# A change to a kernel

A Trainium2 kernel in raw Bass. Each change is traced through the code before it is run; then its result is given, and at the end why.

## The inputs

The reference program's inputs, by name, type and shape:

~~~text
x: float32 [2, 1024, 256]
ctx_512: float32 [2, 77, 128]
g_xattn: float32 [2]
g_ffn: float32 [2]
L0_xattn_Wq: float32 [256, 256]
L0_xattn_bq: float32 [256]
L0_xattn_Wk: float32 [128, 256]
L0_xattn_bk: float32 [256]
L0_xattn_Wv: float32 [128, 256]
L0_xattn_bv: float32 [256]
L0_ffn_w1: float32 [256, 1024]
L0_ffn_b1: float32 [1024]
L0_ffn_w2: float32 [1024, 256]
L0_ffn_b2: float32 [256]
L1_xattn_Wq: float32 [256, 256]
L1_xattn_bq: float32 [256]
L1_xattn_Wk: float32 [128, 256]
L1_xattn_bk: float32 [256]
L1_xattn_Wv: float32 [128, 256]
L1_xattn_bv: float32 [256]
L1_xattn_Wo: float32 [256, 256]
L1_xattn_bo: float32 [256]
L1_ffn_wg: float32 [256, 8]
L1_ffn_w1: float32 [8, 256, 1024]
L1_ffn_b1: float32 [8, 1024]
L1_ffn_w2: float32 [8, 1024, 256]
L1_ffn_b2: float32 [8, 256]
~~~

## The kernel

This version passes the check below. Parts that the changes do not touch are left out, as marked.

~~~python
from contextlib import ExitStack
import concourse.bass as bass
from concourse import mybir
F32 = mybir.dt.float32
F32R = mybir.dt.float32r
BF16 = mybir.dt.bfloat16
I32 = mybir.dt.int32
U32 = mybir.dt.uint32
ALU = mybir.AluOpType
ACT = mybir.ActivationFunctionType
AX_X = mybir.AxisListType.X
P = 128
# ... lines 13 to 21 left out
PIECES = [(0, 4), (4, 4), (8, 4), (12, 2), (14, 2)]
APPLY_AT, TURN_AT, COLUMNS_AT = {7: 0, 11: 1, 15: 2}, {8: 0, 12: 1, 16: 2}, {9: 0, 13: 1}
LAG, LAG_B = 3, 4
def bcast(ap, shape):
    return ap.to_broadcast(shape)
def flamingo_gated_two_layers(nc, x, ctx_512, g_xattn, g_ffn,
                              Wq0, bq0, Wk0, bk0, Wv0, bv0, w1_0, b1_0, w2_0, b2_0,
                              Wq1, bq1, Wk1, bk1, Wv1, bv1, Wo1, bo1, wg, w1, b1, w2, b2, out):
    B, S, D = x.shape
    KEYS, CD = ctx_512.shape[1:]
    FF = w1_0.shape[1]
    NE = wg.shape[1]
    TOK = B * S
    NT = TOK // P
    NC = NT // 4
    KD = D // P
    PAIRS = FF // (2 * P)
# ... lines 39 to 44 stand in the diff
    NB_PAIRS = NC * PAIRS
    RING = 2 * PAIRS
    BLOCKS = [(0, 0, 2), (0, 2, 2)] + [(e, 0, 4) for e in range(1, NE - 1)] + [(NE - 1, 0, 2), (NE - 1, 2, 2)]
    INPUTS = [(0, 0, 2), (0, 2, 2)] + [(e, 0, 4) for e in range(1, NE)]
# ... lines 49 to 56 left out
    with ExitStack() as ctx:
        def sb(name, shape, dt=F32):
            return ctx.enter_context(nc.sbuf_tensor(name, shape, dt))
        def sem(name):
            return ctx.enter_context(nc.semaphore(name))
        xr = sb("residual", [P, NT, D])
        w_hi = sb("w_hi", [P, RING, 2, 2, 256], F32R)
        w_lo = sb("w_lo", [P, RING, 2, 2, 256], F32R)
        w_raw = sb("w_raw", [P, 2, 2, 2, 256])
# ... lines 66 to 70 left out
        tmp = sb("tmp", [P, 8192])
        kv = sb("kv", [P, NE * D])
        Vblk = sb("Vblk", [P, KJ, 4, P + HH])
        wq_hi = sb("wq_hi", [P, KD, D], F32R)
        wq_lo = sb("wq_lo", [P, KD, D], F32R)
        wo = sb("wo", [P, KD, D])
        wg_raw = sb("wg_raw", [P, KD, NE])
        wg_hi = sb("wg_hi", [P, KD, NE], F32R)
        wg_lo = sb("wg_lo", [P, KD, NE], F32R)
        b2_bc = sb("b2_bc", [P, D])
        bo_bc = sb("bo_bc", [P, D])
        NBR = 4 + 8 + 8 * NE + 6
        biasT = sb("biasT", [P, NBR])
        ident = sb("ident", [P, P])
        tri = sb("tri", [P, P], BF16)
        tri_up = sb("tri_up", [P, P], BF16)
        ones_bf = sb("ones_bf", [P, P], BF16)
        gates = sb("gates", [P, 4])
        tg = sb("tg", [P, 4])
        minus_half = sb("minus_half", [P, 4])
        small = sb("small", [P, 32])
        soft = sb("soft", [P, 2, 3, 4])
        nmaxC = sb("nmaxC", [P, 2, HEADS])
        st = sb("st", [P, 2, 4, 6])
        mv = sb("mv", [P, NS, 4, 2])
        ve = sb("ve", [P, NS, 4])
        rstd = sb("rstd", [P, NS, 4])
        shift_by = sb("shift_by", [P, 4, 4])
        slot_gate = sb("slot_gate", [P, SLOT_TILES])
        src_idx = sb("src_idx", [P, SLOT_TILES], I32)
        dst_idx = sb("dst_idx", [P, SLOT_TILES], I32)
        PS = ctx.enter_context(nc.psum_tensor("PS", [P, 8, 512], F32))
        BK0, BQ0, B1_0, B1 = 0, 2, 4, 12
        BQ1, BK1, BV1 = B1 + 8 * NE, B1 + 8 * NE + 2, B1 + 8 * NE + 4
# ... lines 105 to 114 left out
        def take(late, *shape):
            n = 1
            for s in shape:
                n *= s
            a = next(a for a in room if a % 2048 == (1024 if late else 0) and room[a] >= n)
            v = view(a + 1024 - room[a], *shape)
            room[a] -= n
            return v
        wqT = take(0, KD, D)
        wq0_sb = take(0, KD, D)
        KT0 = take(0, KD, 2 * KEYS)
        wk0_sb = take(0, D)
        wv0_sb = take(0, D)
        bias_rows0 = take(0, P)
        ctx_sb = take(0, 2, P)
# ... lines 130 to 149 stand in the diff
        kB = view(2048, 2, 2, 512)
        g0B = view(4096, 2, 2, 512)
        hB = view(6144, 2, 2, 512)
        eC = view(0, 2, HEADS, KEYS)
        eT = view(2464, 2 * KJ, P)
        qT = view(4096, KD, 512)
        conc = view(6080, 2, D)
        concT = view(6592, 2, KD, P)
        yC = view(7104, 2, D)
# ... lines 159 to 194 left out
        spare = Vblk[:, :, :, :].rearrange("p j a n -> p (j a n)")
        onehotA = spare[:, 0:1024].rearrange("p (q n) -> p q n", q=32)
        maskf, posall = [spare[:, a:a + 256].rearrange("p (e k t) -> p e k t", e=NE, k=2) for a in (1024, 1280)]
        gleft = spare[:, 1536:1568].rearrange("p (k t) -> p k t", k=2)
# ... lines 199 to 204 stand in the diff
        yD = view(2048, 2, 4, D)
        tD = view(4096, 4, D)
# ... lines 207 to 215 stand in the diff
        def turned_bank(r):
            if r in (NR - 2, NR - 1):
                return PS[:, 4 + r - NR, :].rearrange("p (k n) -> p k n", k=KD)
            return T
        def logit_columns_bank(c):
            return T[0:NE, 0, :] if c < 3 else PS[0:NE, 4, 256 * (c - 3):256 * (c - 2)]
        def logit_rows_bank(c):
            return LG if c < 3 else PS[:, 7, 288 + 16 * (c - 3):304 + 16 * (c - 3)].rearrange("p (t e) -> p t e", t=2)
        slot_sums = PS[:, 7, 0:96]
        LG = PS[:, 1, 0:4 * NE].rearrange("p (t e) -> p t e", t=4)
# ... lines 226 to 233 stand in the diff
        raw_loaded = [sem(f"raw_loaded{s}") for s in range(2)]
        consts_made = sem("consts_made")
# ... lines 236 to 238 left out
        setup_psum = sem("setup_psum")
        ctx_copied = sem("ctx_copied")
        wqT_copied = sem("wqT_copied")
# ... lines 242 to 247 stand in the diff
        vblk_zeroed = sem("vblk_zeroed")
        bo_psum = sem("bo_psum")
        bo_ready = sem("bo_ready")
        keys_placed = sem("keys_placed")
        late_split = sem("late_split")
        tanh_ready = sem("tanh_ready")
        w_hi_ready = sem("w_hi_ready")
        w_lo_ready = sem("w_lo_ready")
# ... lines 256 to 261 left out
        xlo_ready = sem("xlo_ready")
        a_scores = sem("a_scores")
# ... lines 264 to 270 left out
        shift_ready = sem("shift_ready")
        bias_split = sem("bias_split")
        knot_ready = sem("knot_ready")
        gelu_ready = sem("gelu_ready")
# ... lines 275 to 277 left out
        quant_ready = sem("quant_ready")
        hhi_ready = sem("hhi_ready")
# ... lines 280 to 287 stand in the diff
        q_copied = sem("q_copied")
        c_scores = sem("c_scores")
# ... lines 290 to 342 left out
        def round_used(eng, r):
            s, c = ROUNDS[r] if r < NR else (4, 0)
            if s == 0:
                eng.wait_ge(a_scores, c + 1)
# ... lines 347 to 354 left out
        def step_of(G):
            n, p = divmod(G, PAIRS)
            e, first, count = BLOCKS[n]
            r = NR + (n if e == 0 else e + 1)
            return e, p, first, count, r
        INPUT_AT = [None, 1] + [PAIRS * (e + 1) - 2 for e in range(1, NE)]
        def sums_in_front(n):
            banks = {b for b in (0, 1) if BLOCKS[n][1] <= 2 * b < BLOCKS[n][1] + BLOCKS[n][2]}
# ... lines 363 to 373 stand in the diff
                sp.dma_start(xr[:, 4 * c:4 * c + 4, :], xf[:, 4 * c:4 * c + 4, :]).then_inc(x_loaded[c], 16)
            def for_v0(dst, src):
                sp.dma_start(dst, src).then_inc(v0_loaded, 16)
# ... lines 377 to 387 stand in the diff
            for_v0(gates[:, 0:2], g_xattn.partition_broadcast(P))
# ... lines 389 to 395 stand in the diff
                later(bias_rows[at_row - 4:at_row - 2, :], rows(src))
            for row in (0, 32):
                later(b1_rows[row:row + 8, :], rows(b1_0))
            load_x(3)
            def load_unit(u):
                p = u % PAIRS
                a, b = (w1_0, w2_0) if u < PAIRS else (w1[u // PAIRS - 1], w2[u // PAIRS - 1])
                if u >= 2:
                    sp.wait_ge(w_hi_ready, u - 1)
                    sp.wait_ge(w_lo_ready, u - 1)
                dst = w_raw[:, u % 2, :, :, :]
# ... lines 407 to 412 left out
            def save(d):
                r = round_of(3, d)
                i, n = tiles_of(r)
                sp.wait_ge(x3_ready, i + n)
                sp.dma_start(out_tiles[:, i:i + n, :], xr[:, i:i + n, :]).then_inc(out_init, 16)
                sp.wait_ge(xn_ready, r + 1)
                sp.dma_start(normed_tiles[:, i:i + n, :], xn[:, r % 2, 0:n, :]).then_inc(xn_saved[r % 2], 16)
            load_unit(0)
            load_unit(1)
            for dst, src in ((wq1_raw, Wq1), (wg_raw[:, :, :], wg)):
                sp.dma_start(dst, src.rearrange("(k p) e -> p k e", p=P)).then_inc(query_loaded, 16)
            for dst, src in ((wo[:, :, :], Wo1.rearrange("(k p) e -> p k e", p=P)),
# ... lines 425 to 430 stand in the diff
            load_unit(2 * PAIRS + 1)
# ... lines 432 to 435 left out
            sp.wait_ge(c_scores, 3 * NT)
            sp.dma_start(b2e_bc, b2.rearrange("e d -> (e d)").partition_broadcast(P)
# ... lines 438 to 443 left out
        def _(pool):
            def link(ins, n=[0]):
                n[0] += 1
                ins.then_inc(pool_chain, 1)
                pool.wait_ge(pool_chain, n[0])
            pool.memset(minus_half[:, :], -0.5).then_inc(consts_made, 1)
            link(pool.memset(ident[:, :], 0.0))
            pool.affine_select(out=ident[:, :], in_=ident[:, :], compare_op=ALU.not_equal, fill=1.0,
                               base=0, pattern=[[-1, P]], channel_multiplier=1).then_inc(consts_made, 1)
            link(pool.memset(ones_row, 1.0))
            link(pool.memset(headmask, 1.0))
            link(pool.affine_select(out=headmask, in_=headmask, compare_op=ALU.is_ge, fill=0.0,
                                    base=0, pattern=[[-HD, HH]], channel_multiplier=1))
            pool.affine_select(out=headmask, in_=headmask, compare_op=ALU.is_ge, fill=0.0,
                               base=HD - 1, pattern=[[HD, HH]], channel_multiplier=-1).then_inc(consts_made, 1)
            link(pool.memset(rowmask, 1.0))
            link(pool.affine_select(out=rowmask, in_=rowmask, compare_op=ALU.is_ge, fill=0.0,
                                    base=0, pattern=[[P, KJ], [-KEYS, HH]], channel_multiplier=1))
            pool.affine_select(out=rowmask, in_=rowmask, compare_op=ALU.is_ge, fill=0.0,
                               base=KEYS - 1, pattern=[[-P, KJ], [KEYS, HH]],
# ... lines 464 to 472 left out
            def power(r):
                pool.wait_ge(var_ready, r + 1)
# ... lines 475 to 486 stand in the diff
            power(1)
# ... lines 488 to 500 stand in the diff
            pool.wait_ge(hT_used, NB_PAIRS)
# ... lines 502 to 518 left out
            def gather(i):
# ... lines 520 to 524 left out
                e, first, count = INPUTS[i]
# ... lines 526 to 550 left out
        def _(act):
            def link(ins, n=[0]):
                n[0] += 1
                ins.then_inc(act_chain, 1)
                act.wait_ge(act_chain, n[0])
            def x_hi(r):
# ... lines 557 to 560 left out
                act.activation(xT_hi[:, r % 2, :, 0:n], turned_bank(r)[:, :, 0:n], ACT.Copy).then_inc(xhi_ready, 1)
            def x_copy(r):
                act.wait_ge(tr_ready, r + 1)
                if r >= 2:
                    round_used(act, r - 2)
# ... lines 566 to 594 stand in the diff
                    act.wait_ge(a_tr, c)
                for i in range(4):
# ... lines 597 to 608 stand in the diff
                for h in range(2):
                    ins = act.activation(parbk[:, h, :], biasT[:, BK1:BK1 + KD], ACT.Copy, scale=par[:, h:h + 1])
                link(ins)
                for m in range(KD):
                    for h in range(2):
# ... lines 614 to 629 stand in the diff
                    x_copy(c + 1)
                else:
# ... lines 632 to 652 stand in the diff
                    act.wait_ge(x2_ready, r - NC - 2)
                for i in range(4):
                    ins = act.activation(xn[:, r % 2, i, :], xr[:, 4 * c + i, :], ACT.Identity,
                                         bias=shift_by[:, r % 4, i:i + 1], scale=rstd[:, r % NS, i:i + 1])
                ins.then_inc(xn_ready, 1)
# ... lines 658 to 663 left out
            def copy_queries(c):
                act.wait_ge(q_ready, c + 1)
                for m in range(KD):
# ... lines 667 to 673 stand in the diff
                if g < NB_PAIRS:
# ... lines 675 to 679 left out
                    act.activation(kB[:, g % 2, :, :], kB[:, g % 2, :, :], ACT.Gelu,
# ... lines 681 to 688 stand in the diff
                    k = g - 1
# ... lines 690 to 692 left out
                    act.activation(hT_hi[:, k % 4, :, :], hB[:, k % 2, :, :].bitcast(I32), ACT.Copy,
                                   scale=2.0 ** -8).then_inc(hhi_ready, 1)
# ... lines 695 to 699 left out
            def copy_logits(c):
# ... lines 701 to 704 left out
                act.activation(lgT[0:NE, 0:n], logit_columns_bank(c)[:, 0:n], ACT.Copy).then_inc(lgT_copied, 1)
            for t in range(NT + 2):
                if 1 <= t <= NT:
# ... lines 708 to 711 left out
                    act.activation(eT[:, 0:4, :], AT0.rearrange("p (j n) -> p j n", j=4),
                                   ACT.Copy).then_inc(c_copA, 1)
                    act.wait_ge(c_trB, s + 1)
                    act.activation(eT[:, 4:8, :], AT1.rearrange("p (j n) -> p j n", j=4),
                                   ACT.Copy).then_inc(c_copB, 1)
                    act.wait_ge(c_trA, 2 * s + 2)
                    n = HK - (KJ - 1) * P
                    act.activation(eT[0:n, 8:10, :], AT0[0:n, 0:2 * P].rearrange("p (j n) -> p j n", j=2),
                                   ACT.Copy).then_inc(c_copA, 1)
# ... lines 721 to 729 left out
                if t >= 2:
                    s = t - 2
                    act.wait_ge(c_ctr, s + 1)
                    act.activation(concT[:, s % 2, :, :], AT1[:, 0:256].rearrange("p (k n) -> p k n", k=2),
                                   ACT.Copy).then_inc(c_ctcopied, 1)
# ... lines 735 to 760 left out
            for G in range(NG):
# ... lines 762 to 765 left out
                for f in range(2):
                    col = B1 + 8 * e + 2 * p + f
                    act.activation(gD[:, G % 2, f, 0:P * n], H[:, G % 2, f, 0:P * n], ACT.Gelu,
                                   bias=biasT[:, col:col + 1]).then_inc(e_gelu, 1)
# ... lines 770 to 775 left out
        def _(dve):
# ... lines 777 to 781 left out
            def link(ins):
                dve.wait_ge(dve_chain, mark(ins))
            def stats(r):
# ... lines 785 to 788 left out
                first, n = tiles_of(r)
# ... lines 790 to 797 left out
            def apply(r):
                dve.wait_ge(rstd_ready, r + 1)
                if r >= 2:
                    dve.wait_ge(tr_ready, r - 1)
                if saves_before(r):
                    dve.wait_ge(xn_saved[r % 2], 16 * saves_before(r))
                first, n = tiles_of(r)
                for i in range(n):
                    ins = dve.tensor_scalar(xn[:, r % 2, i, :], xr[:, first + i, :],
                                            mv[:, r % NS, i, 0:1], rstd[:, r % NS, i:i + 1],
                                            ALU.subtract, ALU.mult)
                ins.then_inc(xn_ready, 1)
            def x_lo(r):
                dve.wait_ge(xhi_ready, r - NC + 1)
                n = P * tiles_of(r)[1]
                dve.tensor_tensor(xT_lo[:, r % 2, :, 0:n], turned_bank(r)[:, :, 0:n], xT_hi[:, r % 2, :, 0:n].bitcast(F32),
                                  ALU.subtract).then_inc(xlo_ready, 1)
# ... lines 815 to 817 left out
            link(dve.memset(bias_hl.bitcast(F32), 0.0))
# ... lines 819 to 829 stand in the diff
                dve.tensor_copy(bias_hl[0:8, :], b1_rows[0:8, :])
                link(dve.tensor_copy(bias_hi[32:40, :], b1_rows[32:40, :]))
                dve.tensor_tensor(bias_hl[32:40, :], b1_rows[32:40, :], bias_hi[32:40, :].bitcast(F32),
                                  ALU.subtract).then_inc(bias_split, 1)
            def split_queries():
                dve.wait_ge(query_loaded, 32)
                dve.tensor_copy(wq_hi[:, :, :], wq1_raw)
                link(dve.tensor_copy(wg_hi[:, :, :], wg_raw[:, :, :]))
                dve.tensor_tensor(wq_lo[:, :, :], wq1_raw, wq_hi[:, :, :].bitcast(F32), ALU.subtract)
                dve.tensor_tensor(wg_lo[:, :, :], wg_raw[:, :, :], wg_hi[:, :, :].bitcast(F32),
                                  ALU.subtract).then_inc(late_split, 1)
            def output_units():
                dve.wait_ge(late_loaded, 48)
                dve.tensor_scalar(b2_bc[:, :], b2_bc[:, :], 256.0, None, ALU.mult).then_inc(late_split, 1)
                dve.tensor_scalar(tg_unit, tg[:, 2:3], 2.0 ** -8, None, ALU.mult).then_inc(late_split, 1)
            def shifts(r, n):
                dve.wait_ge(rstd_ready, r + n)
                here = slice(r % 4, r % 4 + n)
                at = slice(r % NS, r % NS + n)
                dve.scalar_tensor_tensor(out=shift_by[:, here, :], in0=mv[:, at, :, 0], scalar=-1.0,
                                         in1=rstd[:, at, :], op0=ALU.mult, op1=ALU.mult).then_inc(shift_ready, 1)
# ... lines 851 to 858 left out
            for c in range(NC):
                dve.wait_ge(a_scores, c + 1)
                if c >= 2:
                    dve.wait_ge(a_exp, 4 * (c - 1))
                dve.tensor_reduce(soft[:, c % 2, 0, :], SA[c % 2], AX_X, ALU.max, negate=True).then_inc(a_max, 1)
# ... lines 864 to 868 left out
                if c + 2 <= NC:
# ... lines 870 to 881 stand in the diff
                dve.wait_ge(grid_ready, g + 1)
# ... lines 883 to 890 left out
            def interpolate(g):
                k = kB[:, g % 2, :, :]
                dve.wait_ge(gelu_ready, 2 * (g + 1))
                dve.tensor_tensor(k, k, g0B[:, g % 2, :, :], ALU.subtract).then_inc(rise_ready, 1)
# ... lines 895 to 904 left out
            def low_half(g):
# ... lines 906 to 908 left out
                dve.scalar_tensor_tensor(out=hT_lo[:, g % 4, :, :], in0=hB[:, g % 2, :, :].bitcast(I32),
                                         scalar=2.0 ** -8, in1=hT_hi[:, g % 4, :, :].bitcast(F32),
                                         op0=ALU.mult, op1=ALU.subtract).then_inc(hlo_ready, 1)
# ... lines 912 to 922 left out
            def shift(t):
# ... lines 924 to 934 left out
                dve.tensor_tensor(eC[:, t % 2, 0:12, :].rearrange("p (b h) k -> p b h k", b=2), big,
                                  bcast(mx[:, 0:12].rearrange("p (b h) -> p b h", b=2).unsqueeze(3),
                                        [P, 2, 6, KEYS]), ALU.add).then_inc(c_shift, 1)
# ... lines 938 to 970 left out
            def normalise(s):
# ... lines 972 to 977 left out
                dve.tensor_tensor(conc[:, s % 2, :].rearrange("p (m h d) -> p m h d", m=2, h=HH),
                                  pv[:, :, 0:P].rearrange("p m (h d) -> p m h d", h=HH),
                                  bcast(rc.unsqueeze(3), [P, 2, HH, HD]), ALU.mult).then_inc(c_conc, 1)
            def heads_residual(s):
                dve.wait_ge(c_wo, s + 1)
                y = yC[:, s % 2, :]
                dve.tensor_tensor(y, AT1[:, 256:512], bo_bc[:, :], ALU.add).then_inc(c_wofree, 1)
# ... lines 985 to 987 left out
            def take_logits(c):
                dve.wait_ge(lg_ready, c + 1)
                first, n = PIECES[c]
                dve.tensor_copy(logits[:, first:first + n, :], logit_rows_bank(c)[:, 0:n, :]).then_inc(lg_copied, 1)
            def top_two(c):
                first, n = PIECES[c]
# ... lines 994 to 1040 left out
            def last_stats(r):
                first, n = tiles_of(r)
                dve.wait_ge(rstd_ready, r - NS + 1)
                for i in range(n):
                    if i == n - 1:
                        heads_residual(first + i)
                    dve.wait_ge(x3_ready, first + i + 1)
# ... lines 1048 to 1065 left out
            dve.tensor_tensor(elog, logits, bcast(top[:, :, 0:1], [P, NT, NE]), ALU.subtract).then_inc(rt_in, 1)
# ... lines 1067 to 1086 left out
            dve.tensor_tensor(onehotA, bcast(al.unsqueeze(2), [P, 32, 32]),
                              bcast(iota_a.unsqueeze(1), [P, 32, 32]), ALU.is_equal).then_inc(rt_tile, 1)
# ... lines 1089 to 1122 left out
            def split_hidden(G):
# ... lines 1124 to 1129 left out
                dve.tensor_tensor(hT_lo[:, k % 4, :, 0:n], gD[:, G % 2, :, 0:n],
                                  hT_hi[:, k % 4, :, 0:n].bitcast(F32), ALU.subtract).then_inc(hlo_ready, 1)
            def low_parts(u):
                dve.wait_ge(w_hi_ready, u + 1)
                dve.tensor_tensor(w_lo[:, u % RING, :, :, :].rearrange("p a b c -> p (a b c)"),
                                  w_raw[:, u % 2, :, :, :].rearrange("p a b c -> p (a b c)"),
                                  w_hi[:, u % RING, :, :, :].rearrange("p a b c -> p (a b c)").bitcast(F32),
                                  ALU.subtract).then_inc(w_lo_ready, 1)
# ... lines 1138 to 1151 left out
            def block_done(n):
                e, first, count = BLOCKS[n]
# ... lines 1154 to 1181 left out
        def _(pe):
# ... lines 1183 to 1187 left out
            def transpose_x(r):
                if r < NR:
                    pe.wait_ge(xn_ready, r + 1)
                if turned_bank(r) is T:
                    T_free()
                else:
                    pe.wait_ge(c_shift, 2 * NT)
                turned[0] += 1
                for i in range(tiles_of(r)[1]):
                    if r >= NR:
                        e = r - NR
                        pe.wait_ge(gathered[e % 2][i], 16 * sum(1 for q in range(e % 2, e + 1, 2) if INPUTS[q][2] > i))
                    for k in range(KD):
                        ins = pe.transpose(turned_bank(r)[:, k, P * i:P * i + P], xn[:, r % 2, i, P * k:P * k + P], ident[:, :])
                    if r == NR and i < 1:
                        keep_warm(3, 3)
                ins.then_inc(tr_ready, 1)
# ... lines 1205 to 1207 left out
            def T_free():
                if turned[0]:
                    pe.wait_ge(xlo_ready, turned[0])
                if queries[0]:
                    pe.wait_ge(q_copied, KD * queries[0])
                if logit_chunks[0]:
                    pe.wait_ge(lgT_copied, logit_chunks[0])
                if logit_rows[0]:
                    pe.wait_ge(lg_copied, logit_rows[0])
            def keep_warm(bank, n):
                for _ in range(n):
                    pe.matmul(PS[:, bank, :].rearrange("p (a b) -> p a b", a=4), ones_bf[:, :],
# ... lines 1220 to 1229 stand in the diff
                                       ident[:, :])
# ... lines 1231 to 1260 stand in the diff
                        ins = pe.matmul(SA[c % 2][:, i, :], (xT_even, xT_odd)[c % 2][:, k, P * i:P * i + P],
                                        KW[:, k, b, :], start=False, stop=(i == 3 and k == KD - 1), skip_group_check=True)
                ins.then_inc(a_scores, 1)
            def attend_turn(c):
                pe.wait_ge(a_exp, 4 * (c + 1))
                if c == 1:
                    pe.wait_ge(keys_placed, 4)
                for i in range(4):
                    ins = pe.transpose(ATA[c % 2][0:KEYS, P * i:P * i + P], eA[:, i, :], ident[:, :])
                ins.then_inc(a_tr, 1)
            def attend_values(c):
                pe.wait_ge(a_trcopied, c + 1)
                if c == 0:
                    pe.wait_ge(v0_copied, 1)
                else:
                    pe.wait_ge(x1_ready, 4 * c)
                for i in range(4):
# ... lines 1278 to 1319 stand in the diff
                e, p = step_of(g - NB_PAIRS)[0:2]
                return (e + 1) * PAIRS + p
            def hidden(g):
                if g < NB_PAIRS:
                    r, first, n = NC + g // PAIRS, 0, 4
                else:
                    _, _, first, n, r = step_of(g - NB_PAIRS)
                    first -= INPUTS[r - NR][1]
                u = unit_of(g)
                pe.wait_ge(xlo_ready, r + 1)
# ... lines 1330 to 1338 stand in the diff
                    pe.wait_ge(bias_split, 1)
                    pe.wait_ge(pick_ready, 1)
                for f in range(2):
                    if g < NB_PAIRS:
                        pe.matmul(H[:, g % 2, f, :].rearrange("p (a b) -> p a b", a=4),
                                  bias_hl, bcast(pick_row[:, 2 * (g % PAIRS) + f, :].unsqueeze(1), [P, 4, P]),
# ... lines 1345 to 1350 left out
            def project(g):
# ... lines 1352 to 1360 left out
                for i in range(tile, tile + count):
                    for f in range(2):
# ... lines 1363 to 1365 left out
                        first = p == 0 and f == 0 and (i % 2 == 0 or alone)
# ... lines 1367 to 1380 left out
            def scores(t, i):
# ... lines 1382 to 1386 left out
                for pair in score_set(i):
                    m, strip = divmod(pair, 4)
                    rows = slice(32 * strip, 32 * strip + 32)
                    bank, slot = divmod(pair, 3)
# ... lines 1391 to 1395 left out
            for g in range(NB_PAIRS + LAG_B):
# ... lines 1397 to 1405 left out
                if g < NB_PAIRS:
# ... lines 1407 to 1412 stand in the diff
                    pe.wait_ge(x1_ready, NT)
                    keep_warm(6, 14)
# ... lines 1415 to 1453 left out
            for t in range(1, NT + 2):
# ... lines 1455 to 1493 left out
                if 1 <= t <= NT:
# ... lines 1495 to 1500 stand in the diff
                            pe.wait_ge(c_copB, s + 1)
# ... lines 1502 to 1505 left out
                        m, j = divmod(jj, KJ)
                        n = min(P, HK - j * P)
                        ins = pe.matmul(pv[:, m, :], eT[0:n, q, :], Vblk[0:n, j, 2 * b + m, :],
# ... lines 1509 to 1589 left out
~~~

## The check

Each version is built for the chip and then run in the instruction-level simulator with its race detector on. The run must end, and the outputs must be finite and agree with the reference within bounds. A version can fail by a data race, a semaphore race, a deadlock, NaN or inf, wrong values, a read of memory that it has not written, or a refusal by the build. The simulator fills memory that was never written with NaN and refuses most reads of bytes that still belong to an earlier tile. The race detector takes semaphore waits and drains, with what follows from them, as order. Queue order serves between TensorE's matmuls and transposes, except in the row-tile case below; on another engine it does not order a compute instruction's write after an earlier compute instruction's read, whatever the distance. It also counts as data races, when nothing orders them, two engines on one PSUM bank and 32-partition quadrant, reads included; two matmuls from different row tiles of one tiling mode into one bank and quadrant; and two Pool instructions in which different Q7 cores both read or both write the same 16 partitions, the cores being counted from each operand's start partition. A wait on an engine's compute instruction covers its earlier compute instructions. Most reads of SBUF or PSUM bytes last written under another tensor's name are refused, padding included.

## Change 1, to the kernel above

~~~diff
--- before.py
+++ after.py
@@ -39,6 +39,7 @@
     HEADS, HD = 16, D // 16
     HH = HEADS // KD
     HK = HH * KEYS
+    KP = KEYS + 1
     KJ = -(-HK // P)
     CAP = 2 * TOK // NE
     SLOT_TILES = NE * CAP // P
@@ -130,20 +131,20 @@
         bias_rows = take(0, P)
         b1_rows = take(0, P)
         wq1_raw = take(0, KD, D)
-        wk1_sb = take(0, D)
         headmask = take(0, HH)
         rowmask = take(0, KJ, HH)
         par = take(0, 2)
         parbk = take(0, 2, KD)
+        wk1_sb = take(0, D)
         eAT = take(1, 512)
         V0 = take(1, 2, D)
-        ctx_rep = take(1, 2, 3, KEYS)
+        ctxT = take(0, 2, KEYS)
+        V1 = take(1, 2, D)
         eA = take(1, 4, KEYS)
         KW = take(1, KD, 2, KEYS)
         wv1_sb = take(1, D)
         bv0_row = take(1, D)
         ones_row = take(1, P)
-        bqk_row = take(1, 2, KEYS)
         bo_row = take(0, D)
         xT_odd = take(1, KD, 512)
         aB = view(0, 2, 2, 512)
@@ -199,6 +200,9 @@
         gate_bf = spare[:, 1568:1616].bitcast(BF16).rearrange("p (a k t) -> p a k t", a=3, k=2)
         b2e_bc = kv[:, 0:NE * D].rearrange("p (e d) -> p e d", e=NE)
         tg_unit = small[:, 19:20]
+        ones_hl, bq_pad = w_hi[0:33, 7, 0, 0, 0:P], w_hi[0:33, 7, 0, 1, 0:2 * KP]
+        bq_pad = bq_pad.rearrange("p (b k) -> p b k", b=2)
+        bq_hl = bq_pad[:, :, 0:KEYS]
         pick_row = w_hi[:, 5, :, :, :].rearrange("p a b c -> p (a b c)").rearrange("p (r n) -> p r n", n=P)
         bias_hl, bias_hi = w_hi[:, 6, 0, 0, 0:P], w_hi[:, 6, 0, 1, 0:P]
         gD = view(0, 2, 2, 512)
@@ -207,9 +211,9 @@
         T = PS[:, 0:2, :]
         H = PS[:, 2:6, :].rearrange("p (s f) n -> p s f n", s=2)
         O = PS[:, 6:8, :].rearrange("p b (t d) -> p (b t) d", d=D)
-        SA = [PS[:, 2 + 2 * i, 0:4 * KEYS].rearrange("p (t n) -> p t n", t=4) for i in range(2)]
+        SA_pad = [PS[:, 2 + 2 * i, 0:4 * KP].rearrange("p (t n) -> p t n", t=4) for i in range(2)]
+        SA = [s[:, :, 0:KEYS] for s in SA_pad]
         ATA = [PS[:, 3 + 2 * i, :] for i in range(2)]
-        VALUES = [PS[:, bank, :] for bank in (3, 2, 5, 4, 3)]
         SC = PS[:, 2:5, :]
         AT0, AT1, PV = PS[:, 5, :], PS[:, 6, :], PS[:, 7, 0:2 * (P + HH)]
         O_last = PS[:, 1:2, 0:D]
@@ -226,8 +230,10 @@
         def score_set(i):
             return [pair for pair in (i, 3 + i, 6 + i) if pair < HEADS // 2]
         x_loaded = [sem(f"x_loaded{c}") for c in range(NC)]
-        first_loaded = sem("first_loaded")
+        ctx_loaded = sem("ctx_loaded")
+        wq0_loaded = sem("wq0_loaded")
         v0_loaded = sem("v0_loaded")
+        v1_loaded = sem("v1_loaded")
         query_loaded = sem("query_loaded")
         setup_loaded = sem("setup_loaded")
         late_loaded = sem("late_loaded")
@@ -242,6 +248,11 @@
         kt_copied = sem("kt_copied")
         kw_copied = sem("kw_copied")
         v0_copied = sem("v0_copied")
+        v1_psum = sem("v1_psum")
+        v1_copied = sem("v1_copied")
+        v1_placed = sem("v1_placed")
+        bq_ready = sem("bq_ready")
+        ones_ready = sem("ones_ready")
         bias_copied = sem("bias_copied")
         par_ready = sem("par_ready")
         pick_ready = sem("pick_ready")
@@ -280,8 +291,6 @@
         hlo_ready = sem("hlo_ready")
         hT_used = sem("hT_used")
         half_done = sem("half_done")
-        val_psum = sem("val_psum")
-        val_copied = sem("val_copied")
         o_free = sem("o_free")
         x2_ready = sem("x2_ready")
         q_ready = sem("q_ready")
@@ -363,11 +372,10 @@
             return max([m + 1 for m in range(n)
                         if banks & {b for b in (0, 1) if BLOCKS[m][1] <= 2 * b < BLOCKS[m][1] + BLOCKS[m][2]}], default=0)
         block = ctx.enter_context(nc.Block())
-        N_FIRST, N_V0, N_LATER = 5, 4, 9
+        N_CTX, N_V0, N_LATER = 4, 4, 8
+        PLACES = [(j, h) for j in range(KJ) for h in range(HH) if KEYS * h < min(P * (j + 1), HK) and KEYS * (h + 1) > P * j]
         @block.sync
         def _(sp):
-            def first(dst, src):
-                sp.dma_start(dst, src).then_inc(first_loaded, 16)
             def later(dst, src):
                 sp.dma_start(dst, src).then_inc(setup_loaded, 16)
             def load_x(c):
@@ -377,11 +385,7 @@
             def rows(src):
                 return src.rearrange("(r p) -> r p", p=P)
             load_x(0)
-            first(ctx_sb[0:KEYS, :, :], ctx_512.rearrange("b k d -> k b d"))
-            first(wk0_sb, Wk0)
-            first(wq0_sb, Wq0.rearrange("(k p) e -> p k e", p=P))
-            first(bias_rows0[BK0:BK0 + 2, :], rows(bk0))
-            first(bias_rows0[BQ0:BQ0 + 2, :], rows(bq0))
+            sp.dma_start(wv1_sb, Wv1).then_inc(v1_loaded, 16)
             load_x(1)
             for_v0(wv0_sb, Wv0)
             for_v0(bv0_row[0:1, :], bv0.rearrange("(r p) -> r p", r=1))
@@ -389,7 +393,6 @@
             for_v0(gates[:, 2:4], g_ffn.partition_broadcast(P))
             load_x(2)
             later(wk1_sb, Wk1)
-            later(wv1_sb, Wv1)
             later(bias_rows[B1_0 - 4:B1_0 + 4, :], rows(b1_0))
             later(bias_rows[B1 - 4:B1 - 4 + 8 * NE, :], b1.rearrange("e (r p) -> (e r) p", p=P))
             for at_row, src in ((BQ1, bq1), (BK1, bk1), (BV1, bv1)):
@@ -425,6 +428,16 @@
                              (b2_bc[:, :], b2_0.partition_broadcast(P)),
                              (bo_row[0:1, :], bo1.rearrange("(r p) -> r p", r=1))):
                 sp.dma_start(dst, src).then_inc(late_loaded, 16)
+            def place_values(j, h):
+                a, b = max(KEYS * h, P * j), min(KEYS * (h + 1), P * (j + 1))
+                heads = slice(HD * h, HD * h + HD)
+                sp.dma_start(Vblk[a - P * j:b - P * j, j, :, heads],
+                             V1[a - KEYS * h:b - KEYS * h, :, :].rearrange("p b (m n) -> p (b m) n", m=KD)[:, :, heads]
+                             ).then_inc(v1_placed, 16)
+            sp.wait_ge(v1_copied, 1)
+            sp.wait_ge(vblk_zeroed, 1)
+            for j, h in PLACES:
+                place_values(j, h)
             for u in range(2, 2 * PAIRS + 1):
                 load_unit(u)
             save(0)
@@ -475,12 +488,15 @@
                 n = tiles_of(r)[1]
                 pool.tensor_tensor(rstd[:, r % NS, 0:n], ve[:, r % NS, 0:n], minus_half[:, 0:n],
                                    ALU.pow).then_inc(rstd_ready, 1)
-            def low_parts(u):
-                pool.wait_ge(w_hi_ready, u + 1)
-                pool.tensor_tensor(w_lo[:, u % RING, :, :, :].rearrange("p a b c -> p (a b c)"),
-                                   w_raw[:, u % 2, :, :, :].rearrange("p a b c -> p (a b c)"),
-                                   w_hi[:, u % RING, :, :, :].rearrange("p a b c -> p (a b c)").bitcast(F32),
-                                   ALU.subtract).then_inc(w_lo_ready, 1)
+            def low_parts(u, a=0, b=2):
+                if a == 0:
+                    pool.wait_ge(w_hi_ready, u + 1)
+                ins = pool.tensor_tensor(w_lo[:, u % RING, a:b, :, :].rearrange("p a b c -> p (a b c)"),
+                                         w_raw[:, u % 2, a:b, :, :].rearrange("p a b c -> p (a b c)"),
+                                         w_hi[:, u % RING, a:b, :, :].rearrange("p a b c -> p (a b c)").bitcast(F32),
+                                         ALU.subtract)
+                if b == 2:
+                    ins.then_inc(w_lo_ready, 1)
             power(0)
             pool.tensor_tensor(pick_row, bcast(ident[:, 0:8].unsqueeze(2), [P, 8, P]),
                                bcast(ident[:, 32:40].unsqueeze(2), [P, 8, P]), ALU.add).then_inc(pick_ready, 1)
@@ -488,13 +504,12 @@
             pool.wait_ge(xn_ready, 2)
             pool.memset(Vblk[:, :, :, 0:P], 0.0).then_inc(vblk_zeroed, 1)
             power(2)
-            power(3)
-            low_parts(0)
-            power(4)
-            low_parts(1)
-            power(5)
-            low_parts(2)
-            low_parts(3)
+            for c in range(1, NC):
+                power(c + 2)
+                low_parts(c - 1, 0, 1)
+                low_parts(c - 1, 1, 2)
+            low_parts(NC - 1, 0, 1)
+            low_parts(NC - 1, 1, 2)
             power(NC + 2)
             power(NC + 3)
             power(2 * NC)
@@ -566,29 +581,41 @@
                 act.activation((xT_even, xT_odd)[r % 2], T, ACT.Copy).then_inc(xlo_ready, 1)
             def high_parts(u):
                 act.wait_ge(raw_loaded[u % 2], 32 * (u // 2 + 1))
+                if u == RING - 1:
+                    act.wait_ge(a_scores, NC)
                 if u >= RING:
                     v = u - RING
                     act.wait_ge(hT_used, NB_PAIRS if v < PAIRS else NB_PAIRS + v + 1)
                 act.activation(w_hi[:, u % RING, :, :, :].rearrange("p a b c -> p (a b c)"),
                                w_raw[:, u % 2, :, :, :].rearrange("p a b c -> p (a b c)"),
                                ACT.Copy).then_inc(w_hi_ready, 1)
+            for dst, src in ((ctx_sb[0:KEYS, :, :], ctx_512.rearrange("b k d -> k b d")), (wk0_sb, Wk0),
+                             (bias_rows0[BK0:BK0 + 2, :], bk0.rearrange("(r p) -> r p", p=P)),
+                             (bias_rows0[BQ0:BQ0 + 2, :], bq0.rearrange("(r p) -> r p", p=P))):
+                act.dma_start(dst, src).then_inc(ctx_loaded, 16)
+            act.dma_start(wq0_sb, Wq0.rearrange("(k p) e -> p k e", p=P)).then_inc(wq0_loaded, 16)
             act.wait_ge(setup_psum, 1)
-            act.activation(ctx_rep, bcast(PS[:, 2, 0:2 * KEYS].rearrange("p (b k) -> p b k", b=2).unsqueeze(2),
-                                          [P, 2, 3, KEYS]), ACT.Copy).then_inc(ctx_copied, 1)
+            act.activation(ctxT, PS[:, 2, 0:2 * KEYS].rearrange("p (b k) -> p b k", b=2), ACT.Copy).then_inc(ctx_copied, 1)
             act.activation(biasT[:, 0:4], PS[:, 2, 256:260], ACT.Copy).then_inc(ctx_copied, 1)
+            act.wait_ge(setup_psum, 2)
+            act.activation(wqT, PS[:, 3, :].rearrange("p (k d) -> p k d", k=KD), ACT.Copy).then_inc(wqT_copied, 1)
             act.wait_ge(ctx_copied, 2)
-            act.wait_ge(setup_psum, 2)
+            act.wait_ge(setup_psum, 3)
             for m in range(KD):
                 ins = act.activation(KT0[:, m, :], PS[:, 4, m * 2 * KEYS:(m + 1) * 2 * KEYS], ACT.Identity,
                                      bias=biasT[:, BK0 + m:BK0 + m + 1])
             ins.then_inc(kt_copied, 1)
-            act.wait_ge(setup_psum, 3)
-            act.activation(KW, PS[:, 6, 0:KD * 2 * KEYS].rearrange("p (m b k) -> p m b k", m=KD, b=2), ACT.Copy)
-            act.activation(bqk_row[0:1, :, :], PS[0:1, 5, 0:2 * KEYS].rearrange("p (b k) -> p b k", b=2),
+            act.wait_ge(setup_psum, 4)
+            act.wait_ge(ones_ready, 1)
+            act.activation(bq_hl, PS[0:33, 5, 0:2 * KEYS].rearrange("p (b k) -> p b k", b=2), ACT.Copy).then_inc(kw_copied, 1)
+            act.activation(KW, PS[:, 6, 0:KD * 2 * KEYS].rearrange("p (m b k) -> p m b k", m=KD, b=2),
                            ACT.Copy).then_inc(kw_copied, 1)
             x_copy(0)
             act.wait_ge(v0_loaded, 16 * N_V0)
             act.activation(tg[:, :], gates[:, :], ACT.Tanh).then_inc(tanh_ready, 1)
+            act.wait_ge(v1_psum, 1)
+            act.activation(V1[0:KEYS, :, :], PS[0:KEYS, 7, :].rearrange("p (b d) -> p b d", b=2),
+                           ACT.Copy).then_inc(v1_copied, 1)
             def exponentials(c):
                 act.wait_ge(a_max, c + 1)
                 if c >= 1:
@@ -597,12 +624,12 @@
                     act.activation(eA[:, i, :], SA[c % 2][:, i, :], ACT.Exp, bias=soft[:, c % 2, 0, i:i + 1],
                                    accum_out=soft[:, c % 2, 1, i:i + 1]).then_inc(a_exp, 1)
             def first_values():
-                act.wait_ge(setup_psum, 4)
+                act.wait_ge(setup_psum, 5)
                 act.wait_ge(tanh_ready, 1)
                 act.activation(V0[0:KEYS, :, :], PS[0:KEYS, 6, :].rearrange("p (b d) -> p b d", b=2), ACT.Copy,
                                scale=tg[0:KEYS, 0:1]).then_inc(v0_copied, 1)
             def second_keys():
-                act.wait_ge(setup_psum, 5)
+                act.wait_ge(setup_psum, 6)
                 act.activation(biasT[:, 4:NBR], PS[:, 5, 320:320 + NBR - 4], ACT.Copy).then_inc(bias_copied, 1)
                 act.wait_ge(bias_copied, 1)
                 act.wait_ge(par_ready, 1)
@@ -614,16 +641,6 @@
                         act.activation(Kpar[:, m, :, h, :], PS[:, 5, m * 2 * KEYS:(m + 1) * 2 * KEYS]
                                        .rearrange("p (b k) -> p b k", b=2), ACT.Identity, scale=par[:, h:h + 1],
                                        bias=parbk[:, h, m:m + 1]).then_inc(keys_placed, 1)
-            def place_values(j):
-                n = min(P, HK - j * P)
-                if j == 0:
-                    act.wait_ge(vblk_zeroed, 1)
-                act.wait_ge(val_psum, j + 1)
-                for h in range(P * j // KEYS, (P * j + n - 1) // KEYS + 1):
-                    ins = act.activation(Vblk[0:n, j, :, HD * h:HD * h + HD],
-                                         VALUES[j][0:n].rearrange("p (a n) -> p a n", a=4)[:, :, HD * h:HD * h + HD],
-                                         ACT.Copy, scale=rowmask[0:n, j, h:h + 1])
-                ins.then_inc(val_copied, 1)
             for c in range(NC):
                 exponentials(c)
                 if c + 1 < NC:
@@ -632,21 +649,15 @@
                     x_hi(NC)
                 if c == 0:
                     first_values()
-                elif c < NC - 1:
-                    place_values(2 * c - 2)
-                    place_values(2 * c - 1)
-                else:
-                    place_values(KJ - 1)
-                    act.wait_ge(bo_psum, 1)
-                    act.activation(bo_bc[:, :], PS[:, 2, 0:D], ACT.Copy).then_inc(bo_ready, 1)
                 act.wait_ge(a_tr, c + 1)
                 act.activation(eAT[0:KEYS, :], ATA[c % 2][0:KEYS, :], ACT.Copy).then_inc(a_trcopied, 1)
                 if c == 0:
                     second_keys()
                 else:
                     high_parts(c - 1)
+            high_parts(NC - 1)
             def apply(r):
-                act.wait_ge(shift_ready, 1 if r == NC + 1 else 2 if r < 2 * NC else 3)
+                act.wait_ge(shift_ready, 1 if r < 2 * NC else 2)
                 act.wait_ge(tr_ready, r - 1)
                 c = ROUNDS[r][1]
                 if r >= NC + 3:
@@ -667,7 +678,6 @@
                     act.activation(qT[:, m, :], T[:, m, :], ACT.Identity,
                                    bias=biasT[:, BQ1 + m:BQ1 + m + 1]).then_inc(q_copied, 1)
             act.activation(small[:, 20:21], small[:, 16:17], ACT.Gelu)
-            apply(NC + 1)
             to_grid(0)
             for g in range(NB_PAIRS + 1):
                 r = NC + g // PAIRS + 1
@@ -681,8 +691,9 @@
                                    bias=small[:, 17:18]).then_inc(gelu_ready, 1)
                     if g + 1 < NB_PAIRS:
                         to_grid(g + 1)
-                    if g == 0:
-                        high_parts(NC - 1)
+                    if g == PAIRS:
+                        act.wait_ge(bo_psum, 1)
+                        act.activation(bo_bc[:, :], T[:, 0, 0:D], ACT.Copy).then_inc(bo_ready, 1)
                 if g == NB_PAIRS:
                     copy_queries(0)
                 if g >= 1:
@@ -819,11 +830,17 @@
             dve.wait_ge(consts_made, 7)
             dve.tensor_reduce(par, headmask.rearrange("p (s h) -> p h s", h=2), AX_X, ALU.add).then_inc(par_ready, 1)
             dve.tensor_copy(Vblk[:, :, :, P:P + HH], bcast(rowmask.unsqueeze(2), [P, KJ, 4, HH]))
+            dve.memset(bq_pad.bitcast(F32), 0.0)
+            link(dve.memset(ones_hl.bitcast(F32), 0.0))
+            dve.tensor_copy(ones_hl[0:1, :], ones_row[0:1, :])
+            dve.tensor_copy(ones_hl[32:33, :], ones_row[32:33, :]).then_inc(ones_ready, 1)
             stats(0)
-            dve.wait_ge(setup_psum, 1)
-            dve.tensor_copy(wqT, PS[:, 3, :].rearrange("p (k d) -> p k d", k=KD)).then_inc(wqT_copied, 1)
             apply(0)
             stats(1)
+            dve.wait_ge(kw_copied, 1)
+            dve.tensor_tensor(bq_hl[32:33], PS[32:33, 5, 0:2 * KEYS].rearrange("p (b k) -> p b k", b=2),
+                              bq_hl[32:33].bitcast(F32),
+                              ALU.subtract).then_inc(bq_ready, 1)
             apply(1)
             def split_first_bias():
                 dve.wait_ge(setup_loaded, 16 * N_LATER)
@@ -870,12 +887,11 @@
                     apply(c + 2)
                 if c == 1:
                     split_first_bias()
-                    split_queries()
-                elif c == 2:
-                    dve.wait_ge(tanh_ready, 1)
-                    output_units()
             x_lo(NC)
-            shifts(NC + 1, 1)
+            apply(NC + 1)
+            split_queries()
+            dve.wait_ge(tanh_ready, 1)
+            output_units()
             dve.wait_ge(late_split, 3)
             def segment(g):
                 a, k = aB[:, g % 2, :, :], kB[:, g % 2, :, :]
@@ -1220,10 +1236,11 @@
                               bcast(ones_bf[:, :].unsqueeze(1), [P, 4, P]), start=True, stop=True)
             pe.wait_ge(consts_made, 5)
             keep_warm(4, 6)
-            pe.wait_ge(first_loaded, 16 * N_FIRST)
+            pe.wait_ge(ctx_loaded, 16 * N_CTX)
             for b in range(2):
                 pe.transpose(PS[:, 2, KEYS * b:KEYS * (b + 1)], ctx_sb[0:KEYS, b, :], ident[0:KEYS, 0:KEYS])
-            pe.transpose(PS[:, 2, 256:260], bias_rows0[0:4, :], ident[0:4, 0:4])
+            pe.transpose(PS[:, 2, 256:260], bias_rows0[0:4, :], ident[0:4, 0:4]).then_inc(setup_psum, 1)
+            pe.wait_ge(wq0_loaded, 16)
             for k in range(KD):
                 for m in range(KD):
                     ins = pe.transpose(PS[:, 3, D * m + P * k:D * m + P * k + P], wq0_sb[:, k, P * m:P * m + P],
@@ -1231,30 +1248,31 @@
             ins.then_inc(setup_psum, 1)
             def keys(bank, w):
                 for m in range(KD):
-                    ins = pe.matmul(PS[:, bank, m * 2 * KEYS:(m + 1) * 2 * KEYS].rearrange("p (b k) -> p b k", b=2),
-                                    w[:, P * m:P * m + P], ctx_rep[:, :, 0, :], start=True, stop=True)
+                    ins = pe.matmul(PS[:, bank, m * 2 * KEYS:(m + 1) * 2 * KEYS], w[:, P * m:P * m + P],
+                                    ctxT.rearrange("p b k -> p (b k)"), start=True, stop=True)
                 return ins
             pe.wait_ge(ctx_copied, 1)
             keys(4, wk0_sb).then_inc(setup_psum, 1)
+            keep_warm(7, 5)
             pe.wait_ge(kt_copied, 1)
+            for k in range(KD):
+                pe.matmul(PS[0:33, 5, 0:2 * KEYS], bcast(biasT[:, BQ0 + k:BQ0 + k + 1], [P, 33]), KT0[:, k, :],
+                          start=(k == 0), stop=(k == KD - 1))
             pe.wait_ge(wqT_copied, 1)
             for m in range(KD):
                 for k in range(KD):
-                    pe.matmul(PS[:, 6, m * 2 * KEYS:(m + 1) * 2 * KEYS], wqT[:, k, P * m:P * m + P], KT0[:, k, :],
-                              start=(k == 0), stop=(k == KD - 1))
-            for k in range(KD):
-                ins = pe.matmul(PS[0:1, 5, 0:2 * KEYS], biasT[:, BQ0 + k:BQ0 + k + 1], KT0[:, k, :],
-                                start=(k == 0), stop=(k == KD - 1))
+                    ins = pe.matmul(PS[:, 6, m * 2 * KEYS:(m + 1) * 2 * KEYS], wqT[:, k, P * m:P * m + P], KT0[:, k, :],
+                                    start=(k == 0), stop=(k == KD - 1))
             ins.then_inc(setup_psum, 1)
             transpose_x(0)
             def attend_scores(c):
                 b = c // (NC // 2)
                 pe.wait_ge(xlo_ready, c + 1)
                 if c == 0:
-                    pe.wait_ge(kw_copied, 1)
-                elif c >= 2:
-                    pe.wait_ge(val_copied, 2 * (c - 1))
-                pe.matmul(SA[c % 2], ones_row[0:1, :], bcast(bqk_row[0:1, b, :].unsqueeze(1), [1, 4, KEYS]),
+                    pe.wait_ge(bq_ready, 1)
+                    pe.wait_ge(ones_ready, 1)
+                    pe.wait_ge(kw_copied, 2)
+                pe.matmul(SA_pad[c % 2], ones_hl, bcast(bq_pad[:, b, :].unsqueeze(1), [33, 4, KP]),
                           start=True, stop=False, skip_group_check=True)
                 for i in range(4):
                     for k in range(KD):
@@ -1278,42 +1296,37 @@
                     ins = pe.matmul(O[:, i, :], eAT[0:KEYS, P * i:P * i + P], V0[0:KEYS, c // (NC // 2), :],
                                     start=True, stop=True)
                 ins.then_inc(a_pv, 1)
-            def values(j):
-                n = min(P, HK - j * P)
-                start = P * j % KEYS
-                for b in range(2):
-                    rows = ctx_rep[:, b, :, :].rearrange("p r k -> p (r k)")[:, start:start + n]
-                    ins = pe.matmul(VALUES[j][0:n, D * b:D * b + D], rows, wv1_sb, start=True, stop=True)
-                ins.then_inc(val_psum, 1)
             def output_bias():
                 pe.wait_ge(late_loaded, 48)
-                pe.matmul(PS[:, 2, 0:D], ones_row[0:1, :], bo_row[0:1, :], start=True, stop=False)
+                T_free()
+                pe.matmul(T[:, 0, 0:D], ones_row[0:1, :], bo_row[0:1, :], start=True, stop=False)
                 for k in range(KD):
-                    ins = pe.matmul(PS[:, 2, 0:D], bcast(biasT[:, BV1 + k:BV1 + k + 1], [P, P]), wo[:, k, :],
+                    ins = pe.matmul(T[:, 0, 0:D], bcast(biasT[:, BV1 + k:BV1 + k + 1], [P, P]), wo[:, k, :],
                                     start=False, stop=(k == KD - 1))
                 ins.then_inc(bo_psum, 1)
+            pe.wait_ge(v1_loaded, 16)
+            for b in range(2):
+                ins = pe.matmul(PS[0:KEYS, 7, D * b:D * b + D], ctxT[:, b, :], wv1_sb, start=True, stop=True)
+            ins.then_inc(v1_psum, 1)
             attend_scores(0)
             transpose_x(1)
             pe.wait_ge(v0_loaded, 16 * N_V0)
             pe.matmul(PS[0:KEYS, 6, :].rearrange("p (b d) -> p b d", b=2), ones_row[0:1, 0:KEYS],
                       bcast(bv0_row[0:1, :].unsqueeze(1), [1, 2, D]), start=True, stop=False, skip_group_check=True)
             for b in range(2):
-                ins = pe.matmul(PS[0:KEYS, 6, D * b:D * b + D], ctx_rep[:, b, 0, :], wv0_sb, start=False, stop=(b == 1),
+                ins = pe.matmul(PS[0:KEYS, 6, D * b:D * b + D], ctxT[:, b, :], wv0_sb, start=False, stop=(b == 1),
                                 skip_group_check=True)
             ins.then_inc(setup_psum, 1)
+            attend_turn(0)
             pe.wait_ge(setup_loaded, 16 * N_LATER)
             keys(5, wk1_sb)
             pe.transpose(PS[:, 5, 320:320 + NBR - 4], bias_rows[0:NBR - 4, :], ident[0:NBR - 4, 0:NBR - 4]
                          ).then_inc(setup_psum, 1)
-            for c in range(NC - 1):
+            for c in range(1, NC):
+                attend_scores(c)
+                transpose_x(c + 1)
+                attend_values(c - 1)
                 attend_turn(c)
-                attend_scores(c + 1)
-                attend_values(c)
-                transpose_x(c + 2)
-                for j in range(2 * c, min(2 * c + 2, KJ)):
-                    values(j)
-            output_bias()
-            attend_turn(NC - 1)
             def unit_of(g):
                 if g < NB_PAIRS:
                     return g % PAIRS
@@ -1330,9 +1343,6 @@
                 pe.wait_ge(w_lo_ready, u + 1)
                 if 2 <= g < NB_PAIRS:
                     pe.wait_ge(grid_ready, g - 1)
-                elif g == 0:
-                    pe.wait_ge(val_copied, KJ)
-                    pe.wait_ge(bo_ready, 1)
                 elif g >= NB_PAIRS + 2:
                     pe.wait_ge(e_gelu, 2 * (g - NB_PAIRS - 1))
                 if g == 0:
@@ -1407,6 +1417,10 @@
                     hidden(g)
                     if g == 0:
                         attend_values(NC - 1)
+                    if g == PAIRS - 1:
+                        output_bias()
+                    if g == PAIRS + 1:
+                        pe.wait_ge(bo_ready, 1)
                     if g % PAIRS == 1:
                         transpose_x(NC + g // PAIRS + 1)
                 if g in (2, 3):
@@ -1495,6 +1509,8 @@
                     b = s // (NT // 2)
                     if s >= 1:
                         pe.wait_ge(c_conc, s)
+                    else:
+                        pe.wait_ge(v1_placed, 16 * len(PLACES))
                     pv = PV.rearrange("p (m n) -> p m n", m=2)
                     for q, jj in enumerate(ORDER):
                         if q == 4:
~~~

### Trace

1. The hunks, in order.
   - `KP = KEYS + 1` is added.
   - `wk1_sb` is taken later. `ctx_rep` and `bqk_row` go. `ctxT` (even area) and `V1` (odd area) are taken from the scratch.
   - `ones_hl`, `bq_pad` and `bq_hl` are laid in `w_hi` slot 7.
   - `SA_pad` is added in banks 2 and 4, and `VALUES` goes.
   - Semaphores: `first_loaded`, `val_psum` and `val_copied` go. `ctx_loaded`, `wq0_loaded`, `v1_*`, `bq_ready` and `ones_ready` come.
   - SP: `Wv1` is loaded early, and `place_values` becomes DMAs from `V1` to `Vblk`. Context loads move to ACT.
   - Pool: `low_parts` is split in halves.
   - ACT: the `setup_psum` counts shift, `wqT` and `V1` copies are added, the `place_values` copies go, `bo_bc` is copied at g == PAIRS, and `apply(NC + 1)` leaves ACT.
   - DVE: it makes `ones_hl` and the low bias row, and applies NC+1. `split_queries` and `output_units` come later.
   - PE: the setup is reordered, `output_bias` moves to g == PAIRS-1 on `T`, and `v1_placed` is awaited at s == 0.

2. Sizes. KD = 2 follows from the two-row bias slots, so D = 256, HH = 8 and HD = 16. The old `VALUES` listed five banks for KJ = 5. Widths that fit are near KEYS = 77: HK = 616 and a last strip of 104 rows. `SA_pad` is 4*78 = 312 words, within one 512-word bank. `bq_pad` is 156 words in a 256-word row. Both fit.

3. Does the split bias compute the right row? PE writes 33 equal rows to bank 5. ACT writes rows 0..32 of `bq_hl` rounded. DVE replaces row 32 with the remainder after `dve.wait_ge(kw_copied, 1)`. `ones_hl` is one only on rows 0 and 32, so hi + lo results. The pad column is zeroed by `dve.memset(bq_pad.bitcast(F32), 0.0)`, and ACT follows that through `ones_ready`. ACT and DVE read bank 5 one after the other by `kw_copied`. Slot 7 is first rewritten in `high_parts(7)`, behind `act.wait_ge(a_scores, NC)`. Closed.

4. Setup counts. `setup_psum` rises at the context transposes (1), `wq0` (2), keys (3), KW (4), V0 (5) and second keys (6). ACT waits for 1, 2, 3, 4, 5, 6 in that order. `ctx_loaded` takes four DMAs and N_CTX = 4. `later` lost only `wv1_sb`, and N_LATER went from 9 to 8. Consistent.

5. Banks in setup. Bank 7 holds `keep_warm`, then V1, then `O`. Is V1 read before `attend_values(0)` writes bank 7? That function waits for `a_trcopied` 1, posted by ACT after its V1 copy, so it is ordered. Bank 6 goes KW, V0, O by `kw_copied` 2 and `v0_copied`. Bank 5 is rewritten by `keys(5)` after `bq_ready`, and ATA[1] waits for `keys_placed` 4. Closed.

6. Cyclic waits? SP waits for `v1_copied` and `vblk_zeroed`. V1 needs only `Wv1`, already issued, and `ctxT`. The zeroing needs `xn_ready` 2, which needs no unit beyond 1. For `bo_psum`, PE issues `output_bias` at g = 3, ACT waits at g = 4, and PE awaits `bo_ready` only at g = 5, after `hidden(5)`. ACT's `to_grid(5)` can therefore finish. No cycle appears.

7. Where do `V1` and `ones_row` live? `take(1, ...)` uses areas with `a % 2048 == 1024`, returned through `view(a + 1024 - room[a])`. That is the same `view` as `aB = view(0, ...)` up to `hB = view(6144, ...)`. With 1024-word areas in ascending order, `eAT` and `V0` fill 1024..2047. `V1` is then 3072..3583, `eA` 3584..3891 and `ones_row` 3892..4019. The room table is left out, but the four B buffers cover all 8192 words of `tmp`, so any such slice lies in one of them.

8. Who orders the readers of `V1` before `kB` overwrites it? `kB = view(2048, 2, 2, 512)` puts slot 1 at 3072..4095, written by ACT and DVE at g = 1, for instance by `dve.tensor_tensor(k, k, g0B...)`. The readers are the SP DMAs that end in `then_inc(v1_placed, 16)`. The semaphore is new, and its only wait is PE's `pe.wait_ge(v1_placed, 16 * len(PLACES))` in phase C, after all of phase B. SP goes on to `load_unit` without waiting. The Trainium skill's DMA page says that only the full completion increment shows a transfer has landed, and that DMAs of one queue are not ordered in completion. Later loads therefore give no order either. The DMA read and the `kB[1]` write are unordered: a race in the detector's terms, even if the DMA usually ends earlier.

9. `output_bias` moved. It reads `ones_row[0:1, :]` and `bo_row[0:1, :]` at g = 3. Following the takes, `bo_row` sits in area 6144, after `wk1_sb` (256) and `ctxT` (154), at 6554..6809. That is `hB` slot 0, used at g = 0 and 2. `ones_row` is in `kB` slot 1, used at g = 1 and 3. Is there a fence? `hidden(3)` has `pe.wait_ge(grid_ready, 2)`, which concerns H and lets DVE continue. `T_free()` waits for T's readers only. PE's read thus meets scratch already reused at g = 0 and 1. DVE's `hB[0]` work for g = 2 and `kB[1]` work for g = 3 has no order with it. Before the change the read stood ahead of the loop, and `g == 0` held `pe.wait_ge(bo_ready, 1)`, now removed. This is a second race, and `bo_bc` would hold wrong numbers as well.

10. Remaining places. `power` still runs 0..NC+1 before NC+2, so `apply(NC + 1)` on DVE finds `rstd_ready`. The `shift_ready` thresholds drop by one with the removed call. `low_parts` posts once per unit, on its second half. `output_bias` in bank 0 follows `T_free()`. These are consistent.

11. Weighing. The setup chains close and no deadlock shows. The unordered pairs are the V1 DMA reads against phase B's scratch, and `output_bias`'s operands against the same scratch. The V1 pair is met first, and since no wait exists before phase C it stands on every schedule. The wrong `bo_bc` would come later. The forecast is a data race.

Verdict before the run: it fails with a data race (chance of passing: 5 in 100).

### Result

The version failed with a data race.

~~~text
RaceCondition: Single-core race (core 0)
READ(tmp) without proper synchronization with prior op WRITE(tmp) which is Activation instruction #59, but this READ is only synchronized with Activation instructions through #57.
Prior Instruction I-703 : ACT Activation out=[dt.float32@tmp_set+3072:[[8192, 128], [1, 1024]]] in=[dt.float32@tmp_set+3072:[[8192, 128], [1, 1024]], dt.float32@small_set+17:[[32, 128], [1, 1]], 1, 0] func=ActivationFunctionType.Gelu  update:S[gelu_ready]++1
Current Instruction I-3161 :  PE Matmult wait:S[xlo_ready]>=6 out=[dt.float32@PS_set:[[4096, 128], [1, 256]]] in=[dt.float32@tmp_set+6554:[[8192, 1], [1, 256]], dt.float32@tmp_set+3892:[[8192, 1], [1, 128]]] start_tensor_calc=True stop_tensor_calc=False tile_size=(32, 128) tile_position=(0, 0) 
~~~

## Trying a fix

Step 9 found this: I-3161 is `output_bias`, reading `bo_row` at 6554 and `ones_row` at 3892; I-703 is ACT's in-place Gelu over `kB` slot 1, words 3072..4095. Issuing `output_bias` on `T` before `hidden(0)` puts both reads ahead of every scratch reuse that follows `hidden(0)`.

~~~diff
--- before.py
+++ after.py
@@ -680,4 +680,6 @@
             act.activation(small[:, 20:21], small[:, 16:17], ACT.Gelu)
             to_grid(0)
+            act.wait_ge(bo_psum, 1)
+            act.activation(bo_bc[:, :], T[:, 0, 0:D], ACT.Copy).then_inc(bo_ready, 1)
             for g in range(NB_PAIRS + 1):
                 r = NC + g // PAIRS + 1
@@ -692,7 +694,4 @@
                     if g + 1 < NB_PAIRS:
                         to_grid(g + 1)
-                    if g == PAIRS:
-                        act.wait_ge(bo_psum, 1)
-                        act.activation(bo_bc[:, :], T[:, 0, 0:D], ACT.Copy).then_inc(bo_ready, 1)
                 if g == NB_PAIRS:
                     copy_queries(0)
@@ -1415,10 +1414,10 @@
                         scores(0, i)
                 if g < NB_PAIRS:
+                    if g == 0:
+                        output_bias()
                     hidden(g)
                     if g == 0:
                         attend_values(NC - 1)
-                    if g == PAIRS - 1:
-                        output_bias()
-                    if g == PAIRS + 1:
+                    if g == 1:
                         pe.wait_ge(bo_ready, 1)
                     if g % PAIRS == 1:
~~~

Both operands are read before `hidden(0)`, whose result likely gates every phase B write to `tmp`. `T_free()` holds bank 0 until `x_lo(NC)`, and `bo_ready` now precedes `transpose_x(NC + 1)`, the next writer of `T`. ACT copies before its loop and needs nothing PE issues after that wait, so no cycle appears. A later fault hidden by this stop, in phase C or the values, remains the main risk. Chance of passing: 80 in 100.

The patched version passed the check.

The run confirms that the patch clears the race and that no second fault shows in the check; it was not run on a chip. It cures the fault: both operands are read before `hidden(0)`. It gives up the place at g == PAIRS - 1, so PE awaits `late_loaded` before `hidden(0)`, and ACT awaits `bo_psum` between `to_grid(0)` and its loop. That `hidden(0)` gates each scratch write rests on left-out lines, as the forecast's "likely" says.

## Why change 1 failed

Between two engines the check takes as order only what follows from waits and drains. `T_free()` waits for the readers of `T`, which says nothing of the scratch that holds a matmul's operands. Before the change, `output_bias()` stood ahead of the loop, and `hidden(0)` awaited `bo_ready`. By the code a chip could be harmed: no printed wait keeps Gelu results from replacing the ones, or hidden values the bias, before they are read, which would give a wrong `bo_bc` (not run).

The trace in hindsight. Step 9 reached the real read and buffer, with the right words and the lost `bo_ready` wait, but called it the second race. It named DVE's work for g = 2 and 3 as unordered and took the reuse at g = 0 and 1 as already done; the message names an ACT Gelu that no wait orders with the read. The lead cause was wrong.

Step 8, "Later loads therefore give no order either", is false for reads: the Trainium skill's DMA page says that when a later descriptor of one engine's queue completes, earlier ones have finished reading. The unit 2 loads follow `place_values` on SP, and ACT awaits them in `high_parts(2)` before the loop. That they reach every engine used rests on left-out lines.

Step 8's conclusion, "a race in the detector's terms", and step 11's "The V1 pair is met first" and "stands on every schedule" fall too: the message names `output_bias`, and the patched version passes with `V1` in the same scratch, the same DMAs and no new wait on `v1_placed`.

To carry over. When an instruction is moved past the start of a phase that reuses scratch, compare the word range of each operand with the new buffers and look for a wait that orders it with each overlapping write. For a DMA that only reads the scratch, check whether an awaited later DMA on the same queue and engines already covers it.
